# A change to a kernel

A Trainium2 kernel in raw Bass. Each change is traced through the code before it is run; then its result is given, and at the end why.

## The inputs

From the reference program:

~~~python
kernel_name = 'mk_flamingo_gated_d1_seqx_r8_79acd5'
~~~

The reference program's inputs, by name, type and shape:

~~~text
x: float32 [2, 512, 128]
ctx_1024: float32 [2, 154, 128]
g_xattn: float32 [1]
g_ffn: float32 [1]
L0_xattn_Wq: float32 [128, 128]
L0_xattn_Wk: float32 [128, 128]
L0_xattn_Wv: float32 [128, 128]
L0_xattn_Wo: float32 [128, 128]
L0_ffn_Wr: float32 [128, 8]
L0_ffn_W1: float32 [8, 128, 512]
L0_ffn_b1: float32 [8, 512]
L0_ffn_W2: float32 [8, 512, 128]
L0_ffn_b2: float32 [8, 128]
~~~

## The kernel

This version passes the check below. Parts that the changes do not touch are left out, as marked.

~~~python
from contextlib import ExitStack
import concourse.bass as bass
from concourse import mybir
F32 = mybir.dt.float32
F32R = mybir.dt.float32r
BF16 = mybir.dt.bfloat16
F16 = mybir.dt.float16
U32 = mybir.dt.uint32
ALU = mybir.AluOpType
ACT = mybir.ActivationFunctionType
AX = mybir.AxisListType
P = 128
B, S, D = 2, 512, 128
C = 154
H, HD = 16, 8
T = B * S
NT = T // P
QT = S // P
C1 = C - P
CP = P + 32
Q1 = S - P
E, F = 8, 512
FC = F // P
TOPK = 2
CAP = max(1, int(T * 1.25 / E))
SLOTS = TOPK * CAP
ST = -(-SLOTS // P)
STORED = E - 2
PLACES = (E * SLOTS // P + 1) * P
LAST = SLOTS - (ST - 1) * P
ROW = 132
SCALE = float(HD) ** -0.5
NEG = -1e30
EPS = 1e-5
FAR = 8192.0
NG = 4 * B
VW = 32
ONES_AT = (2 * HD, HD + 1)
SPLIT_FIRST = 4
# ... lines 40 to 46 left out
def build(nc, x, ctxT, gx, gf, wqT, wkT, wvT, woT, wr, w1, b1T, w2, b2T, out):
    with ExitStack() as stack:
        def sb(name, shape, dt=F32):
            return stack.enter_context(nc.sbuf_tensor(name, shape, dt))
        def psum(name, shape, dt=F32):
            return stack.enter_context(nc.psum_tensor(name, shape, dt))
        def sem(name):
            return stack.enter_context(nc.semaphore(name))
        slots = nc.dram_tensor("slots", (PLACES, ROW), F32, kind="Internal").ap()
# ... lines 56 to 62 stand in the diff
        W2 = sb("W2", [P, 2, FC, D])
        B2 = sb("B2", [P, E])
        G = sb("G", [P, 2])
        zeros = sb("zeros", [P, D])
        slot0 = sb("slot0", [P, ROW])
        identf = sb("identf", [P, P])
# ... lines 69 to 83 left out
        stats = sb("stats", [P, NT, 6])
        mean_var = sb("mean_var", [P, NT, 2])
        rstd = sb("rstd", [P, NT])
        shift = sb("shift", [P, NT])
# ... lines 88 to 115 left out
        w_late = p0_all[:, :].rearrange("p (e w f) -> p e w f", e=E - SPLIT_FIRST, w=2)
        oT = late[:, 2 * B * H * VW:2 * B * H * VW + 2 * S].rearrange("p (t q) -> p t q", t=2)
        inv = sb("inv", [P, NG // 2, QT * 4, 2])
        attn = sb("attn", [P, QT, 2, 4 * 2 * HD])
        attnT = CT[:, :, :].rearrange("p b k -> p (b k)")
        gate = sb("gate", [P, 2])
        x1 = X
        rows = sb("rows", [P, NT, ROW])
        centre = sb("centre", [P, P])
        wo_wr = sb("wo_wr", [P, D + E])
# ... lines 126 to 131 stand in the diff
        best = sb("best", [P, NT, E])
        best_at = sb("best_at", [P, NT, E], U32)
        chosen = sb("chosen", [P, NT, TOPK])
        onehot = sb("onehot", [P, NT, TOPK, E], BF16)
# ... lines 136 to 139 left out
        picked = sb("picked", [P, NT * TOPK, E])
        rank = sb("rank", [P, NT * TOPK])
        first = sb("first", [P, NT * TOPK])
        over = sb("over", [P, NT * TOPK])
# ... lines 144 to 151 left out
        rows_part = top[:, :, :, :].rearrange("p t h d -> p (t h d)").rearrange("p (w t d) -> p w t d", w=2, t=NT)
# ... lines 153 to 155 left out
        def sel(e, t):
            if e < ON_CHIP:
                return sel_first[:, e, t, :] if t < QT else sel_last[:, e, t - QT, :]
            return sel_third[t // QT * (1 + t % QT // 2)][:, t % (QT if t < QT else 2), :]
# ... lines 160 to 163 left out
        w2_low = sb("w2_low", [P, SPLIT_FIRST, 2, FC, D], F32R)
        w2_high = q_pack_all[:, 0:(E - SPLIT_FIRST) * 2 * FC * D].rearrange(
            "p (e w c d) -> p e w c d", e=E - SPLIT_FIRST, w=2, c=FC)
        choice_rows = xn_all[:, :].rearrange("p (k n d) -> p k n d", k=TOPK, n=NT)
# ... lines 168 to 170 left out
        sumT = late[:, 0:2 * QT * P].rearrange("p (h q) -> p h q", h=2)
        fin = X
        def pick(e, n):
# ... lines 174 to 179 stand in the diff
            return W1[:, e % 2] if e < SPLIT_FIRST else w_late[:, e - SPLIT_FIRST, 0]
        def w2_whole(e):
            return W2[:, e % 2] if e < SPLIT_FIRST else w_late[:, e - SPLIT_FIRST, 1].rearrange(
                "p (c d) -> p c d", c=FC)
        def w2_part(e):
            return w2_low[:, e] if e < SPLIT_FIRST else w2_high[:, e - SPLIT_FIRST]
# ... lines 186 to 189 left out
        sc = psum("sc", [P, 4, 512])
        sc1 = psum("sc1", [P, 512])
        av = psum("av", [P, 512])
        turn = [psum(f"turn{n}", [P, 512]) for n in range(2)]
# ... lines 194 to 201 left out
        vec_step = sem("vec_step")
        var_ready, rstd_ready, xn_ready = sem("var_ready"), sem("rstd_ready"), sem("xn_ready")
# ... lines 204 to 209 left out
        turn_full, turn_free = sem("turn_full"), sem("turn_free")
        pack_ready = sem("pack_ready")
        sc_full, sc_free, pv_done = sem("sc_full"), sem("sc_free"), sem("pv_done")
        masked = sem("masked")
        oT_ready = sem("oT_ready")
        w_high, w_split, w_late_split = sem("w_high"), sem("w_split"), sem("w_late_split")
        upto_cleared = sem("upto_cleared")
        cleared, zeroed = sem("cleared"), sem("zeroed")
# ... lines 218 to 224 stand in the diff
        sel_ready, rows_high, rows_split = sem("sel_ready"), sem("rows_high"), sem("rows_split")
        xs_in = [sem(f"xs_in{e}") for e in range(E)]
        xsT_high = sem("xsT_high")
        xsT_ps, xsT_ready = sem("xsT_ps"), sem("xsT_ready")
# ... lines 229 to 234 left out
        choice_in = [[sem(f"choice_in{k}{h}") for h in range(2)] for k in range(TOPK)]
# ... lines 236 to 240 left out
        blocks = ((0, QT), (QT, NT))
        HALVES = ((QT, QT + 2), (QT + 2, NT))
# ... lines 243 to 248 left out
        maxima_first = maxima_todo[:shares[0]]
        FIRST_HEADS = 6
        def maxima_beside(g, n):
# ... lines 252 to 260 stand in the diff
            turns += ["after" for when, _, _ in BESIDE if when == g]
            turns += [("pack", g + 1)] if g + 1 < NG else []
# ... lines 263 to 268 stand in the diff
        @block.sync
        def _(sp):
            sp.dma_start(X[:, 0:QT, :], x_d[:, 0:QT, :]).then_inc(x_in[0], 16)
            sp.dma_start(CT[:, :, 0:C], ctxT[:, :, 0:C]).then_inc(ctx_in, 16)
            sp.dma_start(CT[:, :, C:CP], ctxT[:, :, 0:CP - C]).then_inc(ctx_in, 16)
            sp.dma_start(X[:, QT:NT, :], x_d[:, QT:NT, :]).then_inc(x_in[1], 16)
            sp.dma_start(WV[:, :], wvT).then_inc(wv_in, 16)
            sp.wait_ge(zero_ready, 1)
            sp.dma_start(slots.rearrange("(p n) r -> p n r", p=P),
                         slot0[:, :].unsqueeze(1).to_broadcast([P, PLACES // P, ROW])).then_inc(laid, 16)
            def clear_table(g):
                sp.dma_start(res_d[:, g], zeros[:, :].unsqueeze(1).to_broadcast([P, NT, D])).then_inc(laid, 16)
# ... lines 281 to 286 left out
            sp.dma_start(WO[:, :], woT).then_inc(wo_in, 16)
            sp.dma_start(B2[:, :], b2T).then_inc(wo_in, 16)
            for e in range(E):
                if 2 <= e < SPLIT_FIRST:
                    sp.wait_ge(w_split, e - 1)
                if e == SPLIT_FIRST:
                    sp.wait_ge(pv_done, NG - 1)
                if e == SPLIT_FIRST + 2:
                    sp.wait_ge(pv_done, NG)
                sp.dma_start(w1_whole(e), w1[e]).then_inc(w_in[e], 16)
                sp.dma_start(w2_whole(e), w2[e].rearrange("(c p) d -> p c d", p=P)).then_inc(w_in[e], 16)
            sp.wait_ge(sent, 16 * NT * TOPK)
            sp.wait_ge(xsT_ps, ON_CHIP)
# ... lines 300 to 313 left out
        def _(pool):
            steps = [0]
            def step(ins):
                steps[0] += 1
                ins.then_inc(pool_step, 1)
                pool.wait_ge(pool_step, steps[0])
# ... lines 320 to 410 left out
            def split_weights(n):
                e = n // 2
                pool.wait_ge(w_in[e], 32)
                w, part = ((w1_whole(e), w1_part[:, e]), (w2_whole(e), w2_part(e)))[n % 2]
                step(pool.tensor_copy(part[:, 0], w))
                last = pool.tensor_tensor(part[:, 1], w, part[:, 0], ALU.subtract)
                if n % 2:
                    last.then_inc(w_split, 1)
            def later_keys(g):
                pool.wait_ge(sc_free, 3 * g + 2)
# ... lines 421 to 423 left out
            def send(k, t, choices=range(TOPK)):
                pool.wait_ge(slot_ready, k + 1)
                pool.wait_ge(ediff_ready, k + 1)
                pool.wait_ge(rows_ready, 1 if k == 0 else 2 + t - QT)
                for c in (TOPK * t + n for n in choices):
                    nc.gpsimd.indirect_dma_start(
                        out=slots, out_offset=bass.IndirectOffsetOnAxis(ap=slot_of[:, c:c + 1], axis=0),
                        in_=rows[:, t, :], in_offset=None,
                        bounds_check=E * SLOTS - 1, oob_is_err=False).then_inc(sent, 16)
            for g in range(NG):
                if g == NG - 1:
                    root(blocks[0], 3)
                later_keys(g)
                if g < SPLIT_FIRST:
                    split_weights(2 * g)
                    split_weights(2 * g + 1)
                if g == SPLIT_FIRST:
                    pool.wait_ge(pool_step, steps[0])
                    pool.iota(token_row, pattern=[[1, NT], [NT, P]], base=0, channel_multiplier=0,
# ... lines 443 to 453 stand in the diff
                pool.wait_ge(index_ready, 1 if e <= ON_CHIP else 2)
                pool.wait_ge(y_ready, e + 1)
                for n in range(ST):
                    m = P if n < ST - 1 else LAST
                    nc.gpsimd.indirect_dma_start(
                        out=results, out_offset=bass.IndirectOffsetOnAxis(ap=result_of[0:m, e, n:n + 1], axis=0),
                        in_=y[0:m, e % 2, n, :], in_offset=None,
                        bounds_check=TOPK * T - 1, oob_is_err=False).then_inc(back[e % 2], 16)
        @block.scalar
        def _(act):
            act.dma_start(WK[:, :], wkT).then_inc(wk_in, 16)
            act.dma_start(WQ[:, :], wqT).then_inc(wq_in, 16)
# ... lines 466 to 468 left out
            clear(v_all[:, :], 2 * B * H * VW // D).then_inc(zeroed, 1)
            clear(top[:, :, :, :].rearrange("p t h d -> p (t h d)"), QT * H * 4 * HD // D).then_inc(zeroed, 1)
            act.wait_ge(kv_ps, 1)
            act.activation(kT[:, :, :], sc1[:, 0:B * CP], ACT.Copy).then_inc(kT_ready, 1)
            def turned_rows(b):
                act.wait_ge(xnT_ps, b + 1)
                act.activation(xnT[:, b, :], sc[:, b, :], ACT.Copy).then_inc(xnT_ready, 1)
            def high_queries(b):
                act.wait_ge(q_ps, b + 1)
                act.activation(qT[:, 0, b, :], (sc[:, 2, :], sc1[:, :])[b], ACT.Copy).then_inc(q_high, 1)
# ... lines 479 to 481 left out
            for i in range(4):
                act.wait_ge(k_packed_ps, i + 1)
                act.activation(k_pack[:, i], (sc1, av)[i % 2][:, 0:B * CP].rearrange("p (b k) -> p b k", b=B),
                               ACT.Identity, bias=minus_one[:, :]).then_inc(k_packed, 1)
            def place_values():
                act.wait_ge(kv_ps, 2)
                act.wait_ge(zeroed, 1)
                act.activation(v0[:, :, :, 0:HD],
                               av[:, 0:B * D].rearrange("p (b h d) -> p b h d", b=B, h=H),
                               ACT.Copy).then_inc(v_ready, 1)
                for j in range(4):
                    q = slice(32 * j, 32 * j + C1)
                    last_keys = av[q, B * D:2 * B * D].rearrange("p (b j i d) -> p b j i d", b=B, j=4, i=4)
                    act.activation(v1[q, :, :, j, 0:HD], last_keys[:, :, j], ACT.Copy).then_inc(v_ready, 1)
# ... lines 496 to 498 left out
            def pack(g):
                act.wait_ge(q_packed_ps, g + 1)
                act.activation(q_pack[:, g % 4, g // 4, :], turn[turns.index(("pack", g)) % 2][:, :],
                               ACT.Copy).then_inc(q_packed, 1)
# ... lines 503 to 505 left out
            act.activation(gate[:, :], G[:, :], ACT.Tanh).then_inc(gate_ready, 1)
            def high_weights(e):
                act.wait_ge(w_in[e], 32)
                act.activation(w1_part[:, e, 0], w1_whole(e), ACT.Copy)
                act.activation(w2_part(e)[:, 0], w2_whole(e), ACT.Copy).then_inc(w_high, 1)
            def copy_values(pair):
# ... lines 512 to 518 stand in the diff
                act.wait_ge(consts3, 2)
                act.activation(rows[:, tiles, D + 1], diff[:, tiles], ACT.Exp).then_inc(ediff_ready, 1)
            for g in range(NG):
# ... lines 522 to 524 left out
                for pair in range(2):
                    heads = slice(2 * pair, 2 * pair + 2)
                    act.wait_ge(sc_full, 3 * g + pair + 1)
                    act.activation(p0[:, t, heads, :], sc[:, heads, :], ACT.Exp,
                                   scale=SCALE).then_inc(sc_free, 1)
                act.wait_ge(sc_full, 3 * g + 3)
                act.activation(p1[:, t, :], sc1[:, 0:Q1], ACT.Exp, scale=SCALE).then_inc(sc_free, 1)
                if g + 1 < NG:
                    pack(g + 1)
                if g >= 2 and g % 2 == 0:
# ... lines 535 to 553 stand in the diff
                high_of_rows(*pair)
            def high_rows(e):
                act.wait_ge(xsT_ps, e + 1)
                if e >= 2:
                    act.wait_ge(h_ps, FC * (e - 1))
                act.activation(xsT[:, e % 2, 0, :], gathered(e), ACT.Copy).then_inc(xsT_high, 1)
            def add_bias(e):
# ... lines 561 to 563 left out
                act.activation(yT[:, e % 2, 0:SLOTS], (sc1, av)[e % 2][:, 0:SLOTS], ACT.Identity,
                               bias=B2[:, e:e + 1]).then_inc(yT_ready, 1)
            act.activation(gelu_first[:, :], G[:, 0:1], ACT.Gelu)
            act.wait_ge(wo_in, 32)
            def hidden(e):
                if e >= 2:
                    act.wait_ge(h_split, 2 * e - 2)
                for c in range(FC):
                    act.wait_ge(h_ps, FC * e + c + 1)
                    act.activation(hT[:, e % 2, c, :], sc[:, c, 0:SLOTS], ACT.Gelu,
                                   bias=B1[:, e, c:c + 1]).then_inc(h_ready, 1)
                    if e >= ON_CHIP and c == 1:
                        act.wait_ge(h_ready, FC * e + 2)
                        act.wait_ge(yT_ps, e - 1)
                        act.activation(hT_part[:, e % 2, 0, 0:2, 0:SLOTS], hT[:, e % 2, 0:2, :],
# ... lines 579 to 585 stand in the diff
            for e in range(ON_CHIP, E):
                if e + 1 < E:
                    high_rows(e + 1)
# ... lines 589 to 594 left out
            for k in range(TOPK):
                act.dma_start(choice_rows[:, k, QT:NT], res_d[:, k, QT:NT]).then_inc(choice_in[k][1], 16)
            for h in range(2):
                act.wait_ge(sum_ps, h + 1)
                act.activation(sumT[:, h, :], turn[h][:, :], ACT.Copy).then_inc(sum_copied, 1)
        @block.tensor
        def _(pe):
            uses, full = [0], [0]
# ... lines 603 to 613 left out
            def fill(ps, n):
                for _ in range(n):
                    pe.matmul(ps, identb[:, :], mask_q[:, :, :].rearrange("p h k -> p (h k)"), start=True, stop=True,
                              skip_group_check=True)
# ... lines 618 to 623 left out
            for n in (4, 4, 2):
                pe.matmul(sc[:, 3, 0:n * P].rearrange("p (n d) -> p n d", n=n), zeros[:, :],
                          zeros[:, :].unsqueeze(1).to_broadcast([P, n, P]), start=True, stop=True,
                          skip_group_check=True)
# ... lines 628 to 636 left out
            def turn_rows(b):
                pe.wait_ge(xn_ready, b + 1)
                for t in range(QT):
                    mm = pe.transpose(sc[:, b, t * P:t * P + P], xn[:, QT * b + t, :], identf[:, :])
# ... lines 641 to 728 left out
            def post(k, n):
# ... lines 730 to 753 left out
                if n == 3:
# ... lines 755 to 767 left out
                    for c, u in zip(here, tiles[:-1]):
                        later = len(tiles) - 1 - c
                        mm = pe.matmul(ps[:, (c + 1) * w:len(tiles) * w].rearrange("p (t c) -> p t c", c=w),
                                       ones[:, :], onehot[:, u].rearrange("p k e -> p (k e)").unsqueeze(1)
                                       .to_broadcast([P, later, w]), start=False, stop=True,
                                       skip_group_check=True)
                mm.then_inc(turn_full, 1)
                use_of[n, k] = full[0]
            def router(part):
                ps = bank()
                if part == "weights":
# ... lines 779 to 782 left out
                    mm = pe.matmul(ps[:, D:D + E], centre[:, :], WR[:, :], start=True, stop=True,
                                   skip_group_check=True)
                else:
                    pe.wait_ge(router_ready, 1)
                    for t in range(QT):
                        mm = pe.matmul(ps[:, t * E:t * E + E], xnT[:, part, t * P:t * P + P], WRC, start=(t == 0),
                                       stop=True, skip_group_check=True)
                    if part == 0:
                        mm = pe.matmul(ps[:, QT * E:QT * E + E], WOT, WRC, start=False, stop=True,
                                       skip_group_check=True)
                mm.then_inc(turn_full, 1)
            def pack(g):
# ... lines 795 to 797 left out
                pe.wait_ge(turn_free, use_of["maxima", g])
                pack_maxima(i, ps).then_inc(q_packed_ps, 1)
            def project_values():
# ... lines 801 to 803 left out
                for b in range(B):
                    pe.matmul(av[:, b * D:b * D + D], CT[:, b, 0:P], WV[:, :], start=(b == 0), stop=True,
                              skip_group_check=True)
                for b in range(B):
                    mm = pe.matmul(av[:, (B + b) * D:(B + b) * D + D], CT[:, b, P:P + 128], WV[:, :],
                                   start=False, stop=True, skip_group_check=True)
                mm.then_inc(kv_ps, 1)
# ... lines 811 to 824 left out
            maxima(maxima_first[6:])
            queries(1)
            pe.wait_ge(pack_ready, 2)
# ... lines 828 to 834 stand in the diff
                    pe.wait_ge(kTr_ready, 2)
                maxima(maxima_beside(g, 0))
                if g < NG:
                    scores(g)
                maxima(maxima_beside(g, 1))
                if g == 0:
                    pe.wait_ge(k_ready, 1)
# ... lines 842 to 850 stand in the diff
                if g == 5:
                    fill(av[:, :], 3)
                if g == 6:
                    add_zeros(av[:, :], 4)
                for when, k, n in BESIDE:
                    if when == g:
                        post(k, n)
                if g + 1 < NG:
# ... lines 859 to 865 left out
                if 1 <= g <= NG:
# ... lines 867 to 870 left out
                for when, k, n in BEHIND:
                    if when == g:
                        post(k, n)
                if g in ROUTER:
# ... lines 875 to 884 stand in the diff
                    for t in range(*blocks[k]):
                        pe.wait_ge(ready, 1 if k == 0 else 2 + (t - QT) // 2)
                        mm = pe.matmul(ps, rows_part[:, part, t, :], sel(e, t), start=(t == part == 0),
# ... lines 888 to 903 stand in the diff
                pe.wait_ge(xs_in[e], 16)
                if e < ON_CHIP + 2:
                    pe.wait_ge(turn_free, full[0])
                else:
                    pe.wait_ge(xsT_ready, e - 1)
                for n in range(ST):
                    m = P if n < ST - 1 else LAST
                    mm = pe.transpose(ps[:, n * P:n * P + m], xs[0:m, e, n, 0:D], identf[0:m, 0:m])
                mm.then_inc(xsT_ps, 1)
            def up(e, finished=None, then_gather=None):
                if e < SPLIT_FIRST:
                    pe.wait_ge(w_split, e + 1)
# ... lines 916 to 924 stand in the diff
                        mm = pe.matmul(sc[:, c, 0:SLOTS], w1_part[:, e, wp, c * P:c * P + P],
                                       xsT[:, e % 2, xp, :], start=(wp == xp == 0), stop=(wp == 1))
                    mm.then_inc(h_ps, 1)
# ... lines 928 to 931 left out
            def down(e, chunks=range(FC)):
                ps = (sc1, av)[e % 2][:, 0:SLOTS]
                if e >= 2:
                    pe.wait_ge(y_ready, e - 1)
                for c in chunks:
                    if c % 2 == 0:
                        pe.wait_ge(h_split, 2 * e + c // 2 + 1)
                    for wp, hp in PRODUCTS:
                        mm = pe.matmul(ps, w2_part(e)[:, wp, c, :], hT_part[:, e % 2, hp, c, :],
                                       start=(c == 0 and wp == hp == 0), stop=(c == FC - 1 and wp == 1))
                if chunks[-1] == FC - 1:
                    mm.then_inc(yT_ps, 1)
            def turn_results(e):
                pe.wait_ge(yT_ready, e + 1)
                pe.wait_ge(padded, 1)
                for n in range(ST):
# ... lines 948 to 954 stand in the diff
            down(0, range(FC // 2))
# ... lines 956 to 961 stand in the diff
                if ON_CHIP < e < E - 1:
                    gather(e + 1)
# ... lines 964 to 966 left out
            def pick_results(e, h):
                pe.wait_ge(y_split, e - STORED + 1)
                for n in range(ST):
                    pe.wait_ge(pick_ready, ST * (e - STORED) + n + 1)
                    for part in range(2):
                        mm = pe.matmul(turn[h][:, :], y_part[e - STORED][:, part, n, :],
# ... lines 973 to 975 left out
                if e == E - 1:
                    mm.then_inc(sum_ps, 1)
            def turn_sums(h):
                pe.wait_ge(h_ready, FC * E)
                pe.wait_ge(sum_copied, h + 1)
                for n in range(QT):
                    mm = pe.transpose(sc[:, h, n * P:n * P + P], sumT[:, h, n * P:n * P + P], identf[:, :])
                mm.then_inc(sum_turned, 1)
# ... lines 984 to 993 left out
        def _(dve):
            steps, uses, banks, norms = [0], [0], [0], [0]
            def step(ins):
                steps[0] += 1
                ins.then_inc(vec_step, 1)
                dve.wait_ge(vec_step, steps[0])
            def bank():
                uses[0] += 1
                dve.wait_ge(turn_full, uses[0])
# ... lines 1003 to 1006 left out
            def statistics(tiles, src):
                for t in range(*tiles):
                    last = dve.bn_stats(stats[:, t, :], src[:, t, :])
                step(last)
                for t in range(*tiles):
                    last = dve.bn_aggr(mean_var[:, t, :], stats[:, t, :])
                step(last)
                v = mean_var[:, slice(*tiles), 1]
                dve.tensor_scalar(v, v, EPS, None, ALU.add).then_inc(var_ready, 1)
# ... lines 1016 to 1036 left out
            def copy_turned(dst, k):
                t0, t1 = blocks[k]
                ps = bank()
                dve.tensor_copy(dst[:, t0 % QT * P:t0 % QT * P + (t1 - t0) * P],
                                ps[:, 0:(t1 - t0) * P]).then_inc(turn_free, 1)
# ... lines 1042 to 1055 left out
            def add_attention(k):
                tiles = slice(*blocks[k])
                ps = bank()
                dve.scalar_tensor_tensor(x1[:, tiles, :].rearrange("p t d -> p (t d)"),
                                         ps[:, 0:(tiles.stop - tiles.start) * D], gate[:, 0:1],
                                         X[:, tiles, :].rearrange("p t d -> p (t d)"),
                                         ALU.mult, ALU.add).then_inc(turn_free, 1)
            def residual(k):
                add_attention(k)
                dve.wait_ge(turn_free, uses[0])
                statistics(blocks[k], x1)
            def row_logits(k):
                t0, t1 = blocks[k]
                ps = bank()
                dve.wait_ge(gate_ready, 1)
                dve.scalar_tensor_tensor(logits[:, t0:t1, :], ps[:, 0:(t1 - t0) * E].rearrange("p (t e) -> p t e", e=E),
                                         gate[:, 0:1], given[:, t0:t1, :], ALU.mult, ALU.add).then_inc(turn_free, 1)
                dve.wait_ge(turn_free, uses[0])
            def largest(k):
                for t in range(*blocks[k]):
                    last = dve.max(best[:, t, :], logits[:, t, :])
                return last
            def largest_at(k):
                for t in range(*blocks[k]):
                    last = dve.max_index(best_at[:, t, :], best[:, t, :], logits[:, t, :])
                return last
            def chosen_experts(k):
                t0, t1 = blocks[k]
                return dve.tensor_copy(chosen[:, t0:t1, :], best_at[:, t0:t1, 0:TOPK])
            def mark(k):
                t0, t1 = blocks[k]
                n = t1 - t0
                dve.wait_ge(consts3, 2)
                dve.tensor_tensor(onehot[:, t0:t1].rearrange("p t k e -> p (t k) e"),
                                  expert_no[:, :].unsqueeze(1).to_broadcast([P, n * TOPK, E]),
                                  chosen[:, t0:t1, :].rearrange("p t k -> p (t k)").unsqueeze(2)
                                  .to_broadcast([P, n * TOPK, E]), ALU.is_equal).then_inc(onehot_ready, 1)
                dve.tensor_tensor(diff[:, t0:t1], best[:, t0:t1, 1], best[:, t0:t1, 0], ALU.subtract)
            def places_of_experts(k):
                t0, t1 = blocks[k]
                n = t1 - t0
                cols = slice(TOPK * t0, TOPK * t1)
                dve.wait_ge(onehot_ready, k + 1)
                step(dve.tensor_tensor(picked[:, cols, :].rearrange("p (t k) e -> p t (k e)", k=TOPK),
                                       onehot[:, t0:t1].rearrange("p t k e -> p t (k e)"),
                                       base[:, :, :].rearrange("p k e -> p (k e)").unsqueeze(1)
                                       .to_broadcast([P, n, TOPK * E]), ALU.mult))
                step(dve.tensor_reduce(first[:, cols], picked[:, cols, :], AX.X, ALU.add))
            def choose(k):
                row_logits(k)
                step(largest(k))
                step(largest_at(k))
# ... lines 1108 to 1123 stand in the diff
                t1 = blocks[k][0] + last_one
                shape = [P, t1 - t0, TOPK, CAP]
                if e < ON_CHIP:
                    part = (sel_first, sel_last)[k][:, e, first:last_one]
                else:
                    part = sel_third[k * (1 + first // 2)][:, first % (4 - 2 * k):first % (4 - 2 * k) + last_one - first]
                last = dve.tensor_tensor(part.rearrange("p t (c s) -> p t c s", c=TOPK),
                                         place_no[:, e, :].rearrange("p (c s) -> p c s", c=TOPK).unsqueeze(1)
                                         .to_broadcast(shape),
                                         slot_f[:, TOPK * t0:TOPK * t1].rearrange("p (t c) -> p t c", c=TOPK)
                                         .unsqueeze(3).to_broadcast(shape), ALU.is_equal)
                if done:
                    last.then_inc(sel_ready, 1)
            def low_of_rows(n, t0, t1):
                tiles = slice(t0, t1)
                dve.wait_ge(rows_high, n + 1)
                dve.tensor_tensor(rows_part[:, 1, tiles, :], rows[:, tiles, 0:D], rows_part[:, 0, tiles, :],
                                  ALU.subtract).then_inc(rows_split, 1)
            def scale_difference(k):
                tiles = slice(*blocks[k])
                dve.tensor_tensor(diff[:, tiles], diff[:, tiles], rstd[:, tiles], ALU.mult).then_inc(diff_ready, 1)
            def place(k):
# ... lines 1146 to 1148 left out
                dve.tensor_tensor(picked[:, cols, :],
                                  ps[:, 0:(t1 - t0) * TOPK * E].rearrange("p (c e) -> p c e", e=E),
                                  onehot[:, t0:t1].rearrange("p t k e -> p (t k) e"),
                                  ALU.mult).then_inc(turn_free, 1)
                dve.wait_ge(turn_free, uses[0])
# ... lines 1154 to 1157 left out
                dve.tensor_tensor(slot_of[:, cols], first[:, cols], over[:, cols],
                                  ALU.add).then_inc(slot_ready, 1)
# ... lines 1160 to 1167 left out
            dve.tensor_reduce(minus_one[:, :], minus_raw[:, :, :], AX.XY, ALU.add).then_inc(minus_ready, 1)
# ... lines 1169 to 1171 left out
            dve.tensor_tensor(kTr[:, 0, 0:FIRST_HEADS],
                              kT_part[:, 0, 0, 0:C].unsqueeze(1).to_broadcast([P, FIRST_HEADS, C]),
                              head_mask[:, :, :].rearrange("p i j -> p (i j)")[:, 0:FIRST_HEADS].unsqueeze(2)
                              .to_broadcast([P, FIRST_HEADS, C]), ALU.mult).then_inc(kTr_first, 1)
# ... lines 1176 to 1185 left out
            def after(k, n):
                if n == 0:
                    copy_turned(attnT, k)
                if n == 1:
                    choose(k)
                if n == 2:
# ... lines 1192 to 1198 stand in the diff
                    normalise(FOLD.index(g))
                maxima(maxima_beside(g, 2))
                for when, k, n in BESIDE:
                    if when == g:
                        after(k, n)
                if g + 1 < NG:
# ... lines 1205 to 1208 left out
                    if when == g:
                        after(k, n)
                if g == NG - 2:
# ... lines 1212 to 1220 stand in the diff
                    dve.tensor_scalar(centre[:, :], identf[:, :], -1.0 / D, None, ALU.add).then_inc(centre_ready, 1)
# ... lines 1222 to 1240 stand in the diff
                    dve.wait_ge(xs_in[e], 16)
                second = xs[:, batch, :, D + 1]
                in_row = [P, batch.stop - batch.start, ST]
                dve.tensor_tensor(result_of[:, batch, :], xs[:, batch, :, D], table_row[:, batch, :],
                                  ALU.add).then_inc(index_ready, 1)
                dve.tensor_scalar(share[:, 0, batch, :], second, 1.0, None, ALU.add)
                step(dve.tensor_tensor(share[:, 1, batch, :], second,
                                       chosen_first[:, :].unsqueeze(1).to_broadcast(in_row), ALU.max))
                step(dve.reciprocal(share[:, 2, batch, :], share[:, 0, batch, :]))
                dve.scalar_tensor_tensor(slot_weight[:, batch, :], share[:, 1, batch, :], gate[:, 1:2],
                                         share[:, 2, batch, :], ALU.mult, ALU.mult).then_inc(weights_ready, 1)
# ... lines 1252 to 1255 left out
            def results_out(e):
# ... lines 1257 to 1260 left out
                dve.tensor_tensor(y[:, e % 2, :, :] if e < STORED else y_last[:, e - STORED], (sc1, av)[e % 2][:, 0:ST * D]
                                  .rearrange("p (n d) -> p n d", d=D),
                                  slot_weight[:, e, :].unsqueeze(2).to_broadcast([P, ST, D]),
                                  ALU.mult).then_inc(y_ready, 1)
# ... lines 1265 to 1278 left out
            def low_weights(e):
                dve.wait_ge(w_high, e - SPLIT_FIRST + 1)
# ... lines 1281 to 1286 left out
                                  ALU.is_equal).then_inc(pick_ready, 1)
            def split_results(e):
                i = e - STORED
# ... lines 1290 to 1303 stand in the diff
            results_and_weights(slice(0, 3))
            results_out(0)
            results_out(1)
            low_rows(3)
            split_hidden(2)
            low_weights(SPLIT_FIRST + 1)
            low_rows(4)
            split_hidden(3)
            low_weights(SPLIT_FIRST + 2)
# ... lines 1313 to 1341 left out
            for c in range(NPIECES):
# ... lines 1343 to 1345 left out
                dve.tensor_tensor(fin[:, tiles, :], fin[:, tiles, :], sc[:, h, at * P:(at + n) * P].rearrange(
                    "p (n d) -> p n d", n=n), ALU.add).then_inc(fin_ready, 1)
# ... lines 1348 to 1375 left out
    done = run_bass_kernel_spmd(nc, [arrays], core_ids=[0])
    return done.results[0]["out"].reshape(B, S, D)
~~~

## The check

Each version is built for the chip and then run in the instruction-level simulator with its race detector on. The run must end, and the outputs must be finite and agree with the reference within bounds. A version can fail by a data race, a semaphore race, a deadlock, NaN or inf, wrong values, a read of memory that it has not written, or a refusal by the build. The simulator fills memory that was never written with NaN and refuses most reads of bytes that still belong to an earlier tile.

## Change 1, to the kernel above

~~~diff
--- before.py
+++ after.py
@@ -56,7 +56,9 @@
         results = nc.dram_tensor("results", (TOPK * T, D), F32, kind="Internal").ap()
         X = sb("X", [P, NT, D])
         CT = sb("CT", [P, B, P + 4 * 32])
-        WQ, WK, WV, WO = (sb(n, [P, D]) for n in ("WQ", "WK", "WV", "WO"))
+        WKQ = sb("WKQ", [P, 2 * D])
+        WK, WQ = WKQ[:, 0:D], WKQ[:, D:2 * D]
+        WV, WO = (sb(n, [P, D]) for n in ("WV", "WO"))
         WR = sb("WR", [P, E])
         W1 = sb("W1", [P, 2, F])
         B1 = sb("B1", [P, E, FC])
@@ -126,6 +128,7 @@
         WOT = wo_wr[:, 0:D]
         WRC = wo_wr[:, D:D + E]
         WOR = sb("WOR", [P, E])
+        gated = WKQ[:, 0:D + E]
         std = sb("std", [P, NT])
         given = sb("given", [P, NT, E])
         logits = sb("logits", [P, NT, E])
@@ -174,6 +177,7 @@
             return w1_all[:, 2 * F * n:2 * F * n + T] if e == STORED else w2_low[:, n].rearrange("p w c d -> p (w c d)")
         y_part = [pick(e, ST)[:, 0:2 * ST * D].rearrange("p (w n d) -> p w n d", w=2, n=ST)
                   for e in range(STORED, E)]
+        SELECTED = {(0, 0): 1, (1, 0): 2, (0, 1): 3, (1, 1): 5, (2, 0): 6, (2, 1): 7}
         def gathered(e):
             return ((sc1, av)[e] if e < ON_CHIP else turn[e % 2])[:, 0:SLOTS]
         def w1_whole(e):
@@ -218,7 +222,10 @@
         gate_ready = sem("gate_ready")
         rows_ready = sem("rows_ready")
         onehot_ready, slot_ready = sem("onehot_ready"), sem("slot_ready")
-        centre_ready, router_ready = sem("centre_ready"), sem("router_ready")
+        centre_ready, router_ready, gated_ready = sem("centre_ready"), sem("router_ready"), sem("gated_ready")
+        fold_ps, attn_ready, attnT_ps, attnT_ready = (
+            sem(n) for n in ("fold_ps", "attn_ready", "attnT_ps", "attnT_ready"))
+        x1_ps, x1_copied = sem("x1_ps"), sem("x1_copied")
         diff_ready, ediff_ready = sem("diff_ready"), sem("ediff_ready")
         sent = sem("sent")
         shift_ready = sem("shift_ready")
@@ -252,9 +259,9 @@
             todo = maxima_todo[sum(shares[:g + 1]):sum(shares[:g + 2])]
             cut = (0, 1, 2, 3, 4, 5, None) if g else (0, 1, 2, 4, 5, 6, None)
             return todo[cut[n]:cut[n + 1]]
-        FOLD = (3, 5, 7, 9)
+        FOLD = (3, 5, 7)
         turns = shares[0] * ["maximum"] + [("pack", 0)]
-        for g in range(NG + 2):
+        for g in range(NG + 1):
             turns += ["maximum" for n in (0, 1) for _ in maxima_beside(g, n)]
             turns += [("fold", FOLD.index(g))] if g in FOLD else []
             turns += ["maximum" for _ in maxima_beside(g, 2)]
@@ -263,6 +270,13 @@
             turns += ["maximum" for n in (3, 4, 5) for _ in maxima_beside(g, n)]
             turns += ["after" for when, _, _ in BEHIND if when == g]
             turns += ["router"] if g in ROUTER else []
+        FOLDED, TURNED = (sc[:, 3, :], sc1[:, :]), (sc[:, 0, :], av[:, :])
+        def last_x1(t):
+            h, c = divmod(t - QT, 2)
+            return sc[:, 1 + h, c * (D + E):c * (D + E) + D]
+        def last_logits(t):
+            h, c = divmod(t - QT, 2)
+            return sc[:, 1 + h, c * (D + E) + D:(c + 1) * (D + E)]
         def fold_use(pair):
             return sum(t[0] != "pack" for t in turns[:turns.index(("fold", pair)) + 1])
         block = stack.enter_context(nc.Block())
@@ -443,11 +457,11 @@
                               allow_small_or_imprecise_dtypes=True).then_inc(token_ready, 1)
             pool.wait_ge(laid, 16 * (1 + TOPK))
             pool.wait_ge(consts3, 2)
-            for t in range(QT - 1):
+            for t in range(QT // 2):
                 send(0, t)
-            send(0, QT - 1, range(TOPK - 1))
             root(blocks[1], 4)
-            send(0, QT - 1, range(TOPK - 1, TOPK))
+            for t in range(QT // 2, QT):
+                send(0, t)
             for t in range(QT, NT):
                 send(1, t)
             for e in range(STORED):
@@ -512,7 +526,10 @@
                 act.wait_ge(pv_done, 2 * pair + 2)
                 if pair >= 2:
                     act.wait_ge(turn_full, fold_use(pair - 2))
-                act.activation(oT[:, pair % 2, :], av[:, :], ACT.Copy).then_inc(oT_ready, 1)
+                pieces = 1 if pair < NG // 2 - 1 else 2
+                for n in range(pieces):
+                    q = slice(S // pieces * n, S // pieces * (n + 1))
+                    act.activation(oT[:, pair % 2, q], av[:, q], ACT.Copy).then_inc(oT_ready, 1)
             def exp_of_difference(k):
                 tiles = slice(*blocks[k])
                 act.wait_ge(diff_ready, k + 1)
@@ -535,19 +552,29 @@
                     copy_values(g // 2 - 1)
                 if g == NG - 1:
                     exp_of_difference(0)
+            def copy_attention(h):
+                q = slice(2 * P * h, 2 * P * (h + 1))
+                act.wait_ge(attnT_ps, h + 1)
+                act.activation(attnT[:, q], TURNED[h][:, q], ACT.Copy).then_inc(attnT_ready, 1)
             def normalised(tiles):
                 act.wait_ge(shift_ready, 1)
                 for t in range(*tiles):
-                    act.activation(rows[:, t, 0:D], x1[:, t, :], ACT.Identity, bias=shift[:, t:t + 1],
+                    act.activation(rows[:, t, 0:D], last_x1(t), ACT.Identity, bias=shift[:, t:t + 1],
                                    scale=rstd[:, t:t + 1]).then_inc(rows_ready, 1)
             def high_of_rows(t0, t1):
                 tiles = slice(t0, t1)
                 act.wait_ge(rows_ready, 1 + max(0, t1 - QT))
                 act.activation(rows_part[:, 0, tiles, :], rows[:, tiles, 0:D], ACT.Copy).then_inc(rows_high, 1)
+            def keep_residual(h):
+                act.wait_ge(x1_ps, h + 1)
+                act.activation(x1[:, slice(*HALVES[h]), :], sc[:, 1 + h, 0:2 * (D + E)].rearrange(
+                    "p (t c) -> p t c", t=2)[:, :, 0:D], ACT.Copy).then_inc(x1_copied, 1)
             high_of_rows(*blocks[0])
             copy_values(NG // 2 - 1)
-            for e in range(SPLIT_FIRST, E):
-                high_weights(e)
+            for h in range(2):
+                copy_attention(h)
+            high_weights(SPLIT_FIRST)
+            high_weights(SPLIT_FIRST + 1)
             exp_of_difference(1)
             for pair in HALVES:
                 normalised(pair)
@@ -579,7 +606,11 @@
                                        ACT.Copy).then_inc(h_high, 1)
             for e in range(ON_CHIP):
                 high_rows(e)
+                if e == 0:
+                    for h in range(2):
+                        keep_residual(h)
                 hidden(e)
+                high_weights(SPLIT_FIRST + 2 + e)
             add_bias(0)
             high_rows(ON_CHIP)
             add_bias(1)
@@ -828,7 +859,7 @@
             pe.wait_ge(q_ready, 1)
             pack(0)
             pe.wait_ge(consts3, 1)
-            for g in range(NG + 2):
+            for g in range(NG + 1):
                 if g == 0:
                     pe.wait_ge(kTr_ready, 1)
                 if g == 2:
@@ -842,9 +873,6 @@
                     pe.wait_ge(q_ready, 2)
                 if g < NG:
                     last_scores(g)
-                if g == NG + 1:
-                    pe.wait_ge(sc_free, 3 * NG)
-                    fill(sc[:, 0, :], 4)
                 if g in FOLD:
                     fold_parts(FOLD.index(g))
                 maxima(maxima_beside(g, 2))
@@ -875,10 +903,10 @@
                     router(ROUTER[g])
             def gather_on_chip(e, k):
                 ps = gathered(e)
-                pe.wait_ge(sel_ready, (1, 1, 2)[e] if k == 0 else e + 3)
+                pe.wait_ge(sel_ready, SELECTED[e, k])
                 if k == 0:
                     pe.wait_ge(sc_free, 3 * NG)
-                    pe.wait_ge(oT_ready, NG // 2)
+                    pe.wait_ge(oT_ready, NG // 2 + 1)
                 if e == ON_CHIP:
                     pe.wait_ge(turn_free, full[0])
                 for part, ready in enumerate((rows_high, rows_split)):
@@ -888,16 +916,54 @@
                                        stop=(t == NT - 1 and part == 1), skip_group_check=True)
                 if k:
                     mm.then_inc(xsT_ps, 1)
+            def gather_first():
+                for first in range(QT, NT, 2):
+                    pe.wait_ge(sel_ready, SELECTED[0, 1] + first // 2 - 2)
+                    for part, ready in enumerate((rows_high, rows_split)):
+                        pe.wait_ge(ready, first // 2)
+                        for t in range(first, first + 2):
+                            mm = pe.matmul(gathered(0), rows_part[:, part, t, :], sel(0, t), start=False,
+                                           stop=(t == NT - 1 and part == 1), skip_group_check=True)
+                mm.then_inc(xsT_ps, 1)
+            def add_rows(h):
+                tiles = slice(*HALVES[h])
+                o = sc[:, 1 + h, 0:2 * (D + E)].rearrange("p (t c) -> p t c", t=2)
+                pe.wait_ge(router_ready, 3)
+                pe.matmul(o[:, :, 0:D], identf[:, :], X[:, tiles, :], start=True, stop=False, skip_group_check=True)
+                pe.matmul(o[:, :, D:D + E], identf[:, :], given[:, tiles, :], start=False, stop=False,
+                          skip_group_check=True)
+            def fold_half(h):
+                pe.wait_ge(oT_ready, NG // 2 + h)
+                for t in range(2 * h, 2 * h + 2):
+                    mm = pe.transpose(FOLDED[h][:, t * P:t * P + P], oT[:, 1, t * P:t * P + P], identf[:, :])
+                mm.then_inc(fold_ps, 1)
+            def turn_attention(h):
+                pe.wait_ge(attn_ready, h + 1)
+                for t in range(2 * h, 2 * h + 2):
+                    mm = pe.transpose(TURNED[h][:, t * P:t * P + P], attn[:, t].rearrange("p n d -> p (n d)"),
+                                      identf[:, :])
+                mm.then_inc(attnT_ps, 1)
+            def add_attention(h):
+                pe.wait_ge(attnT_ready, h + 1)
+                pe.wait_ge(gated_ready, 1)
+                for c in range(2):
+                    q = (2 * h + c) * P
+                    mm = pe.matmul(sc[:, 1 + h, c * (D + E):(c + 1) * (D + E)], attnT[:, q:q + P], gated,
+                                   start=False, stop=True, skip_group_check=True)
+                mm.then_inc(x1_ps, 1)
             pe.wait_ge(sc_free, 3 * NG)
-            fill(sc[:, 0, :], 4)
-            post(1, 0)
-            fill(sc[:, 0, :], 4)
-            post(1, 1)
-            post(1, 2)
+            add_rows(0)
+            for h in range(2):
+                fold_half(h)
+            turn_attention(0)
+            add_rows(1)
+            turn_attention(1)
+            for h in range(2):
+                add_attention(h)
             gather_on_chip(0, 0)
             gather_on_chip(1, 0)
+            fill(sc[:, 3, :], 4)
             post(1, 3)
-            gather_on_chip(2, 0)
             fill(sc[:, 0, :], 8)
             def gather(e):
                 ps = turn[e % 2]
@@ -916,9 +982,9 @@
                 else:
                     pe.wait_ge(w_late_split, e - SPLIT_FIRST + 1)
                 pe.wait_ge(xsT_ready, e + 1)
-                if e == 0:
-                    pe.wait_ge(sc_free, 3 * NG)
                 for c in range(FC):
+                    if e == 0 and c:
+                        pe.wait_ge(x1_copied, min(c, 2))
                     if e:
                         pe.wait_ge(h_ready, FC * (e - 1) + c + 1)
                     for wp, xp in PRODUCTS:
@@ -948,7 +1014,7 @@
                     mm = pe.transpose((sc1, av)[e % 2][:, n * P:n * P + P], yT[:, e % 2, n * P:n * P + P],
                                       identf[:, :])
                 mm.then_inc(y_ps, 1)
-            gather_on_chip(0, 1)
+            gather_first()
             fill(sc[:, 3, :], 4)
             up(0)
             gather_on_chip(1, 1)
@@ -956,6 +1022,7 @@
             up(1)
             down(0, range(FC // 2, FC))
             turn_results(0)
+            gather_on_chip(2, 0)
             gather_on_chip(2, 1)
             down(1)
             for e in range(ON_CHIP, E):
@@ -1108,16 +1175,36 @@
                 step(chosen_experts(k))
                 mark(k)
                 places_of_experts(k)
-            def choose_and_add(k):
-                row_logits(k)
-                step(largest(k))
-                largest_at(k)
-                add_attention(k)
-                dve.wait_ge(turn_free, uses[0])
-                statistics(blocks[k], x1)
-                step(chosen_experts(k))
-                mark(k)
-                places_of_experts(k)
+            def normalise_half(h):
+                n = slice(8 * h, 8 * h + 8)
+                ps = FOLDED[h].rearrange("p (n d) -> p n d", d=VW)[:, n]
+                dve.wait_ge(fold_ps, h + 1)
+                step(dve.reciprocal(inv[:, 3, n], ps[:, :, 2 * HD:2 * HD + 2]))
+                dve.tensor_tensor(attn[:, 2 * h:2 * h + 2, 1].rearrange("p t (j r d) -> p t j r d", j=4, r=2),
+                                  ps[:, :, 0:2 * HD].rearrange("p (t j) (r d) -> p t j r d", t=2, r=2),
+                                  inv[:, 3, n].rearrange("p (t j) r -> p t j r", t=2).unsqueeze(4)
+                                  .to_broadcast([P, 2, 4, 2, HD]),
+                                  ALU.mult).then_inc(attn_ready, 1)
+            def choose_last():
+                tiles = range(*blocks[1])
+                for h, pair in enumerate(HALVES):
+                    dve.wait_ge(x1_ps, h + 1)
+                    for t in range(*pair):
+                        dve.bn_stats(stats[:, t, :], last_x1(t))
+                    for t in range(*pair):
+                        last = dve.max(best[:, t, :], last_logits(t))
+                step(last)
+                for t in tiles:
+                    last = dve.bn_aggr(mean_var[:, t, :], stats[:, t, :])
+                step(last)
+                v = mean_var[:, slice(*blocks[1]), 1]
+                dve.tensor_scalar(v, v, EPS, None, ALU.add).then_inc(var_ready, 1)
+                for t in tiles:
+                    last = dve.max_index(best_at[:, t, :], best[:, t, :], last_logits(t))
+                step(last)
+                step(chosen_experts(1))
+                mark(1)
+                places_of_experts(1)
             def select_rows(k, e, first=0, last_one=QT, done=True):
                 dve.wait_ge(slot_ready, k + 1)
                 t0 = blocks[k][0] + first
@@ -1192,7 +1279,7 @@
                     residual(k)
                 if n == 3:
                     place(k)
-            for g in range(NG + 2):
+            for g in range(NG + 1):
                 maxima(maxima_beside(g, 0))
                 maxima(maxima_beside(g, 1))
                 if g in FOLD:
@@ -1212,9 +1299,8 @@
                     layernorm(blocks[0], x1, rows, rows_ready)
                     scale_difference(0)
                 if g == NG - 1:
-                    select_rows(0, 0, done=False)
-                    select_rows(0, 1)
-                    select_rows(0, 2, 0, 1, False)
+                    select_rows(0, 0)
+                    low_of_rows(0, *blocks[0])
                 if g == 1:
                     dve.wait_ge(rstd_ready, 2)
                     dve.tensor_tensor(std[:, :], mean_var[:, :, 1], rstd[:, :], ALU.mult)
@@ -1222,19 +1308,23 @@
                     dve.wait_ge(centre_ready, 1)
                 if g in ROUTER:
                     router(ROUTER[g])
-            select_rows(0, 2, 1, 3, False)
-            copy_turned(attnT, 1)
-            low_of_rows(0, *blocks[0])
-            select_rows(0, 2, 3, QT)
-            choose_and_add(1)
+                if g == SPLIT_FIRST:
+                    dve.wait_ge(gate_ready, 1)
+                    dve.tensor_scalar(gated[:, 0:D], WO[:, :], gate[:, 0:1], None, ALU.mult)
+                    dve.tensor_scalar(gated[:, D:D + E], WOR[:, :], gate[:, 0:1], None,
+                                      ALU.mult).then_inc(gated_ready, 1)
+            for h in range(2):
+                normalise_half(h)
+            select_rows(0, 1)
+            choose_last()
             dve.wait_ge(rstd_ready, 4)
             last_tiles = slice(*blocks[1])
             dve.scalar_tensor_tensor(shift[:, last_tiles], mean_var[:, last_tiles, 0], -1.0, rstd[:, last_tiles],
                                      ALU.mult, ALU.mult).then_inc(shift_ready, 1)
             scale_difference(1)
             place(1)
-            select_rows(1, 0)
             for n, pair in enumerate(HALVES):
+                select_rows(1, 0, 2 * n, 2 * n + 2)
                 low_of_rows(1 + n, *pair)
             def results_and_weights(batch):
                 for e in range(batch.start, batch.stop):
@@ -1290,14 +1380,15 @@
                 dve.wait_ge(y_ready, e + 1)
                 step(dve.tensor_copy(y_part[i][:, 0], y_last[:, i]))
                 dve.tensor_tensor(y_part[i][:, 1], y_last[:, i], y_part[i][:, 0], ALU.subtract).then_inc(y_split, 1)
-            select_rows(1, 1, 0, 3, False)
+            select_rows(1, 1, 0, 2, False)
             low_rows(0)
-            select_rows(1, 1, 3, QT)
-            select_rows(1, 2, 0, 2, False)
-            select_rows(1, 2, 2, QT)
+            select_rows(1, 1, 2, QT)
+            select_rows(0, 2)
             split_hidden(0, (0,))
             low_rows(1)
             split_hidden(0, (2,))
+            select_rows(1, 2, 0, 2, False)
+            select_rows(1, 2, 2, QT)
             split_hidden(1)
             low_rows(2)
             low_weights(SPLIT_FIRST)
~~~

### Trace

1. The diff in order.
 - WK and WQ become halves of one SBUF tensor WKQ [128, 256]. `gated = WKQ[:, 0:D + E]` covers all of WK and 8 columns of WQ.
 - SELECTED lists values of `sel_ready`. New semaphores: gated_ready, fold_ps, attn_ready, attnT_ps, attnT_ready, x1_ps, x1_copied.
 - FOLD loses its fourth entry, and the `g` loops on PE, DVE and in `turns` shrink to NG + 1.
 - FOLDED, TURNED, last_x1 and last_logits use banks sc[0..3], sc1 and av.
 - GpSimd: the send order around `root(blocks[1], 4)`.
 - ScalarE: oT of the last pair in two pieces, copy_attention, normalised from PSUM, keep_residual, late high_weights.
 - PE: add_rows, fold_half, turn_attention, add_attention, gather_first, and `gather_on_chip(2, ...)` moved.
 - DVE: normalise_half, choose_last, the gated product, and the order of select_rows.

2. Count of `sel_ready`. DVE issues select_rows(0,0) gives 1; (0,1) gives 2; (1,0,0,2) gives 3; (1,0,2,4) gives 4; (1,1,0,2,False) none; (1,1,2,QT) gives 5; (0,2) gives 6; (1,2,0,2,False) none; (1,2,2,QT) gives 7. SELECTED is keyed (e, k): (0,0) 1, (1,0) 2, (0,1) 3, (1,1) 5, (2,0) 6, (2,1) 7. gather_first waits 3 + 4//2 − 2 = 3 and 3 + 6//2 − 2 = 4. All agree. `pe.wait_ge(ready, first // 2)` gives 2 then 3, equal to the three increments of rows_high and rows_split.

3. Count of `oT_ready`. NG = 8, so pairs 0, 1, 2 add one each and pair 3 adds two: 5. fold_half(h) waits 4 + h, and gather_on_chip waits 5. Piece n covers columns 256n to 256n+255, and fold_half(h) reads tiles 2h and 2h+1, the same columns. For pair 3, `pair >= 2` waits on turn_full at fold_use(1), an index still in `turns`. fold_use(3) is never called. Both pieces read av after pv_done 8.

4. PSUM banks in the tail. add_rows(0) writes sc[1] after sc_free 24, when every exp has read sc and sc1. fold_half(0) writes sc[3], fold_half(1) writes sc1. turn_attention(0) writes sc[0]. turn_attention(1) writes av[:, 256:512]. Could ScalarE still be reading av for oT? attn_ready 2 follows fold_ps 2, which follows oT_ready 5, so that is ordered. Does ScalarE read av and PE write it together afterwards? copy_attention(1) reads av after attnT_ps 2, and gather_on_chip(1,0) writes av after add_attention(1), which waited attnT_ready 2. Closed.

5. gather_on_chip(0,0) writes sc1 with start. DVE reads sc1 in normalise_half(1) until attn_ready 2, which PE waited on. The reciprocal is a `step`, and both reads come before `attn_ready` 2. `fill(sc[:, 3, :], 4)` writes sc[3], last read by normalise_half(0), covered by attn_ready 1. The fill(sc[:, 0, :], 8) follows copy_attention(0), covered by attnT_ready 1.

6. Accumulation bits. In add_rows the first matmul starts bank sc[1+h]; the second has start=False over columns 0:D left alone and D:D+E of each group. Output c*(136)+128 to +136 is untouched by the first, so its bit is clear and it overwrites. add_attention then accumulates over all 272 columns. `gated` supplies WO scaled by gate and WOR scaled by gate. The left-out router lines define `given` from xn-like logits; the old code computed gate times ps plus given, the same sum. For fp32 identity products, identf, X and given are all F32.
 Is `given` for tiles 4..7 complete? PE waits router_ready 3. router_ready is waited at 1 elsewhere; its increments lie in left-out lines, so whether 3 marks the last of them is not printed.

7. The old choose order: logits tile for blocks[1] came from `row_logits(1)`, fed by post(1,1), which took attnT and WOR. The WOR and WRC lines are partly left out. The gated product runs at g == 4 on DVE and reads WOR. Who writes WOR and is it before g == 4? It comes from the router part 0, in ROUTER's left-out values, plus the wait on WO through wo_in. In the DVE hunk at g == SPLIT_FIRST the only wait is `dve.wait_ge(gate_ready, 1)`. ScalarE's gate activation needs only G, while `sp.dma_start(WO[:, :], woT).then_inc(wo_in, 16)` counts on wo_in. Is there a DVE wait on wo_in in an earlier printed line? DVE's only visible guard near it is `dve.wait_ge(centre_ready, 1)`. PE's router("weights") and the WO transpose in left-out lines must wait wo_in, and DVE's bank() waits their turn_full. DVE router("weights") evacuates WOT from a PE transpose of WO; a wait through that chain orders the WO load before the DVE read, provided it is before g == 4. The hunk stands after `router(ROUTER[g])`, so placement at 4 follows a router use. WOR is read after its own write, whose completion wait is a left-out line.

8. WKQ reuse. gated overwrites WK and the first 8 columns of WQ on DVE at g == 4. PE reads of WK finish before queries(1) and those of WQ with it, and q_ready 2 is waited by PE during g == 0 or 1. DVE at g == 4 has taken turn_full from maxima matmuls issued after those queries, so PE completion in program order covers them.

9. x1 for the last block. x1 = X. PE reads X tiles 4..7 in add_rows. ScalarE keep_residual writes X[4:8] after x1_ps, which follows add_rows on PE in order. Who reads X later? `fin = X`, final lines; the wait that DVE needs before the printed add to fin is fin_ready with sum_turned, and sum_turned follows up(0), which waited x1_copied 2. Closed for the printed add. ScalarE `normalised` reads sc[1+h] after shift_ready. DVE also reads sc[1], sc[2] in choose_last: max_index is stepped before shift. keep_residual runs after normalised, so no DVE and ScalarE reading of one bank at once.

10. Is there a bank conflict between DVE reading sc[1] and PE writing? DVE half 0 reads sc[1] after x1_ps 1, while PE writes sc[2]. Different banks. Next, up(0) writes sc[0] at c=0 without the old sc_free wait: sc[0]'s last reader was copy_attention(0), closed in step 5. c=1 waits x1_copied 1, c=2 waits 2, and c=3 also. keep_residual follows high_rows(0), and high_rows(0) waits xsT_ps 1, from gather_first before up(0). up(0) waits xsT_ready 1, from DVE low_rows(0), which needs xsT_high 1. No cycle.

11. Progress of DVE and PE. post(1,3) needs DVE onehot for place(1): turn_full. PE reaches it after gather_on_chip(0,0) and (1,0): sel_ready 1 and 2 precede choose_last, and rows_split 1 comes at g = 7. low_of_rows(0) needs rows_high 1, from `high_of_rows(*blocks[0])`, issued after ScalarE's g loop, whose last exps need sc_full 24. DVE holds at g == 7 until then. Does PE need DVE before it? At g = 7 the scores precede; the maxima and q packs for later heads are done. pv of group 7 at g = 8 needs only exps and masks; masks by DVE are possible, but `masked` increments lie in left-out lines, likely GpSimd's or DVE's before this point. ScalarE's exp_of_difference(0) waits diff_ready 1, from g == NG−2. Closed on the printed lines.

12. turn_free with gather_on_chip(2, 0). It waits full[0], the count after post(1,3). Its bank is turn[0]; the bits of turn[0] restart. `gather_on_chip(2, 1)` follows immediately. high_rows(2) comes after add_bias(0), needing xsT_ps 3. add_bias(0) needs down(0), before it. split_hidden(0,(0,)) precedes low_rows(1); select_rows(0,2) precedes both. split_hidden(0) needs ScalarE hidden(0), which needs up(0), after low_rows(0). Good.

13. High weights. high_weights(6) overwrites w2_high and w1_part high slots, needing w_in 6, loaded after pv_done 8. With e=0,1,2 presumably ON_CHIP = 3, high_weights(SPLIT_FIRST + 2 + e) would reach 8 for e=2, beyond E−1 = 7. ON_CHIP's value is left out; the question is its value. The old `(1, 1, 2)[e]` covers e up to 2, `if e == ON_CHIP: wait turn_free` and `gathered` uses `(sc1, av)[e] if e < ON_CHIP` with two entries, so ON_CHIP = 2. Then e = 0, 1 give 6, 7: in range. DVE low_weights(6) comes after split_hidden(3), and w_high counts in order 4, 5, 6, 7. low_weights(6) waits 3, met early enough by ScalarE.

14. The second-expert GpSimd reorder: send(0, 2) and (0, 3) now follow root(blocks[1], 4), which waits var_ready from choose_last. sent totals 16 as before. rstd_ready 4 does not depend on send(0, 2) and (0, 3). Its total is unchanged. slot_ready 1 is already met.

15. attn legality: attn[:, t, 1] is written for pair 3, with index 0 by pair 2 in the g = 7 fold. turn_attention reads both; pair 2's write by DVE precedes in the queue, but attn_ready is attached only to the second. The Trainium skill says VectorE's queue is strict FIFO, and pair 2's write is followed by a stepped reciprocal. The inv slot 3 has [P, 16, 2], matching 8 entries per half. The attnT write by ScalarE overwrites CT data read by the block-0 add, whose turn was evacuated at g ≤ 8; fold_half chains through attn_ready after that evacuation. Closed.

16. Nothing printed fails. The riskiest new access is the DVE product of WO and WOR into WKQ, closed by the router chain and PE order as far as shown, with the router_ready count of 3 resting on left-out lines. The forecast is a pass, with a race at those places as the remaining risk.

Verdict before the run: it passes the check (chance of passing: 70 in 100).

### Result

The version passed the check.

## Why change 1 passed

A near version failed with a data race:

~~~text
PsumBankConflict: PSUM bank conflict (core 0): DVE READ(sc) and the earlier PE WRITE(sc) both use PSUM bank 3, partitions 0-31, and nothing orders them: the earlier instruction is PE instruction #294 and engine DVE is only synchronized with PE instructions through #292.
Prior Instruction I-1181 :  PE Matmult out=[dt.float32@sc_set+1920:[[2048, 128], [1, 128]]] in=[dt.float32@identf_set:[[128, 128], [1, 128]], dt.float32@late_set+2944:[[3072, 128], [1, 128]]] start_tensor_calc=True stop_tensor_calc=True is_transpose=True tile_size=(128, 128) tile_position=(0, 0)  update:S[fold_ps]++1
[cut]
~~~

From that version to this one:

~~~diff
--- before.py
+++ after.py
@@ -271,4 +271,5 @@
             turns += ["after" for when, _, _ in BEHIND if when == g]
             turns += ["router"] if g in ROUTER else []
+        FOLDED, TURNED = (sc[:, 3, :], sc1[:, :]), (sc[:, 0, :], av[:, :])
         def last_x1(t):
             h, c = divmod(t - QT, 2)
@@ -555,5 +556,5 @@
                 q = slice(2 * P * h, 2 * P * (h + 1))
                 act.wait_ge(attnT_ps, h + 1)
-                act.activation(attnT[:, q], sc[:, 0, q], ACT.Copy).then_inc(attnT_ready, 1)
+                act.activation(attnT[:, q], TURNED[h][:, q], ACT.Copy).then_inc(attnT_ready, 1)
             def normalised(tiles):
                 act.wait_ge(shift_ready, 1)
@@ -935,10 +936,10 @@
                 pe.wait_ge(oT_ready, NG // 2 + h)
                 for t in range(2 * h, 2 * h + 2):
-                    mm = pe.transpose(sc[:, 3, t * P:t * P + P], oT[:, 1, t * P:t * P + P], identf[:, :])
+                    mm = pe.transpose(FOLDED[h][:, t * P:t * P + P], oT[:, 1, t * P:t * P + P], identf[:, :])
                 mm.then_inc(fold_ps, 1)
             def turn_attention(h):
                 pe.wait_ge(attn_ready, h + 1)
                 for t in range(2 * h, 2 * h + 2):
-                    mm = pe.transpose(sc[:, 0, t * P:t * P + P], attn[:, t].rearrange("p n d -> p (n d)"),
+                    mm = pe.transpose(TURNED[h][:, t * P:t * P + P], attn[:, t].rearrange("p n d -> p (n d)"),
                                       identf[:, :])
                 mm.then_inc(attnT_ps, 1)
@@ -955,5 +956,4 @@
             for h in range(2):
                 fold_half(h)
-            fill(sc1[:, :], 1)
             turn_attention(0)
             add_rows(1)
@@ -963,5 +963,5 @@
             gather_on_chip(0, 0)
             gather_on_chip(1, 0)
-            fill(turn[0][:, :], 4)
+            fill(sc[:, 3, :], 4)
             post(1, 3)
             fill(sc[:, 0, :], 8)
@@ -1178,5 +1178,5 @@
             def normalise_half(h):
                 n = slice(8 * h, 8 * h + 8)
-                ps = sc[:, 3, :].rearrange("p (n d) -> p n d", d=VW)[:, n]
+                ps = FOLDED[h].rearrange("p (n d) -> p n d", d=VW)[:, n]
                 dve.wait_ge(fold_ps, h + 1)
                 step(dve.reciprocal(inv[:, 3, n], ps[:, :, 2 * HD:2 * HD + 2]))
~~~

The easiest place to break is the tail's overlap by halves. DVE's `normalise_half(0)` starts at `fold_ps` 1, while PE is free to run `fold_half(1)`, since `oT_ready` 5 depends on ScalarE and not on that DVE read.

In the near version both halves were transposed into `sc[:, 3, ...]`. The message shows this. The PE write at sc_set+1920 is 3*512 + 3*128, the last tile of the second half, and it carries `fold_ps`. It is PE instruction #294, while DVE is synchronized only through #292, which is likely the first half's signalling transpose. The DVE read is therefore likely in `normalise_half(0)`.

The two halves use different columns. The deciding rule, in the message and on the PSUM page of the Trainium skill, is that two engines must not access one bank × 32-partition quadrant unordered. The skill page says a chip raises `PSUM_COLLISION` even at disjoint columns; the near version itself was not run on a chip.

`FOLDED, TURNED = (sc[:, 3, :], sc1[:, :]), (sc[:, 0, :], av[:, :])` keeps this version right: PE writes sc1 while DVE reads bank 3. DVE reads sc1 only after `fold_ps` 2, and PE rewrites it in `gather_on_chip(0, 0)` only after `attn_ready` 2. TURNED separates the ScalarE copy from PE's second turn in the same way.

The trace in hindsight. The forecast was right. Step 4 decided it by placing the halves in sc[3] and sc1, and step 5 closed the later reuse. Neither asked whether DVE could read half 0 during PE's write of half 1, the hazard the near run hit; step 10 asked that only for sc[1] and sc[2].

Step 14 says "sent totals 16 as before"; there are 16 sends, each adding 16, so `sent` reaches 256, the value waited for. Step 9 calls `fin_ready` a wait that DVE needs before adding to `fin`; the printed add increments `fin_ready` instead, and its own wait is in left-out lines. Step 8's "finish before queries(1)" has no printed support, as the body of `queries` is left out. Steps 6, 7, 8, 11 and 15 also lean on left-out lines for `router_ready` 3, ROUTER, `q_ready`, `masked` and the block-0 copy. The pass reports no fault in the simulator at those places.

To carry over. When a change splits a step into halves so that one engine reads the first while PE writes the second, check that the halves lie in different PSUM banks or different 32-partition quadrants, or that a wait orders them; disjoint columns of one bank × quadrant do not suffice.
